# A change to a kernel

A Trainium2 kernel in raw Bass. Each change is traced through the code before it is run; then its result is given, and at the end why.

## The inputs

The reference program's inputs, by name, type and shape:

~~~text
x: float32 [16, 128, 512]
ctx_2048: float32 [16, 128, 512]
L0_xattn_w: float32 [512]
L0_xattn_u: float32 [512]
L0_ffn_gate_w: float32 [8, 512]
L0_ffn_expert_gate_w: float32 [8, 256, 512]
L0_ffn_expert_up_w: float32 [8, 256, 512]
L0_ffn_expert_down_w: float32 [8, 512, 256]
L0_ffn_shared_gate_w: float32 [1024, 512]
L0_ffn_shared_up_w: float32 [1024, 512]
L0_ffn_shared_down_w: float32 [512, 1024]
L0_ffn_shared_expert_gate_w: float32 [1, 512]
~~~

## The kernel

This version passes the check below. Parts that the changes do not touch are left out, as marked.

~~~python
from contextlib import ExitStack
import concourse.bass as bass
from concourse import mybir
F32, F16, I32, U32 = mybir.dt.float32, mybir.dt.float16, mybir.dt.int32, mybir.dt.uint32
ALU, ACT, AX = mybir.AluOpType, mybir.ActivationFunctionType, mybir.AxisListType
ds = bass.ds
P = 128
B, T, H = 16, 128, 512
E, IE, IS, TOPK = 8, 256, 1024, 2
HC = H // P
IC = IE // P
SU = IS // IE
NSLOT = (TOPK * B * T + E * (P - 1)) // P
GUW, DW = HC * 2 * IE, IC * H
UW = GUW + DW
LAG = 2
NX = LAG + 1
NB = 6
SPLIT0 = 1
XS = 1024.0
EPS = 1e-5
RN = E + 1
SHARED, ROUTER = E, E + 1
S_GU, S_D, TANH, KAPPA, YINV = range(5)
HI_LO = [(0, 0), (0, 1), (1, 0)]
WKV0 = E * UW
SH0 = WKV0 + 4 * 2 * H
N_EXP = SU * B
GATHERS = NB
RESULTS = 4
PADS = B * T
LISTS = E * B
XW = H + E
LW = 8
TOP_STEPS, GATE_STEPS, NORM_STEPS, SCALE_STEPS = 3, 1, 3, 10
CONSTS_FIRST, CONSTS, WKVC = 9, 19, 6
LIST_STEPS, ZEROS, PROBS = 5, 8, 4
PART = B - 3
WAIT_STEPS = 5
def wait_from(eng, sem, value):
    if not (isinstance(value, int) and value <= 0):
        eng.wait_ge(sem, value)
def span(ap, start, n):
    return ap[:, start:start + n] if isinstance(start, int) else ap[:, ds(start, n)]
def rows(dram, t):
    return dram[t * P:(t + 1) * P, :] if isinstance(t, int) else dram[ds(t * P, P), :]
SQUARED_IN = [2] + list(range(3, 2 * E - 2, 2))
def squares_of(i):
    return SQUARED_IN.index(i) if i in SQUARED_IN else None
def turns(turn, first=0):
    for i in range(first, B):
        turn(i, None if i < LAG else i - LAG, squares_of(i), squares_of(i - 1), squares_of(i - 2),
             0 if i == SQUARED_IN[0] + 2 else squares_of(i - 3) or None)
class Link:
    def __init__(self, eng, sem):
        self.eng, self.sem, self.n = eng, sem, 0
    def __call__(self, ins):
        self.n += 1
        ins.then_inc(self.sem, 1)
        self.eng.wait_ge(self.sem, self.n)
def build(nc, x, ctx_t, wu, wr, wgu, wd, out):
    ctx = ExitStack()
    with ctx:
        def sb(name, shape, dt=F32):
            return ctx.enter_context(nc.sbuf_tensor(name, shape, dt))
        def bank(name):
            return ctx.enter_context(nc.psum_tensor(name, [P, 512], F32))
        def sems(names):
            return [ctx.enter_context(nc.semaphore(n)) for n in names.split()]
        xn_dram = nc.dram_tensor("xn_rows", (B * T + P, XW), F32).ap()
        ids_dram = nc.dram_tensor("lists", ((LISTS + 1) * P, LW), I32).ap()
# ... lines 72 to 75 left out
        xb, cb = sb("xb", [P, NB * XW]), sb("cb", [P, 2 * H])
        kb, yb, xnb = sb("kb", [P, H]), sb("yb", [P, H]), sb("xnb", [P, H])
# ... lines 78 to 80 left out
        hb = [sb(f"hb{i}", [P, IE]) for i in range(2)]
        hx = [sb(f"hx{i}", [P, 2 * IE], F16) for i in range(2)]
        junk = sb("junk", [P, GUW // 2], mybir.dt.bfloat16)
        ident, ones = sb("ident", [P, P]), sb("ones", [P, P])
        all16, tri16 = sb("all16", [P, P], F16), sb("tri16", [P, P], F16)
        wkvc, wu_sb = sb("wkvc", [P, 8, HC]), sb("wu_sb", [P, 2 * HC])
        wr_raw, wr_hl = sb("wr_raw", [P, HC * RN]), sb("wr_hl", [P, 2, HC * RN], F16)
        st6, mv, nrm = sb("st6", [P, 2, 6]), sb("mv", [P, 2, 2]), sb("nrm", [P, 2, 4])
        mhalf, warm = sb("mhalf", [P, 1]), sb("warm", [P, 1])
        ssq, ssqe = sb("ssq", [P, 2 * SU]), sb("ssqe", [P, 4])
        scw, scf, sci = sb("scw", [P, 2]), sb("scf", [P, 10]), sb("sci", [P, 9], I32)
        scl = sb("scl", [P, (E + 2) * 5])
        lga, mxa, ix8 = sb("lga", [P, B * RN]), sb("mxa", [P, B * 8]), sb("ix8", [P, 8], U32)
        sg = sb("sg", [P, 1])
        chosen = sb("chosen", [P, TOPK])
        gate = sb("gate", [P, B])
        ones2, mask, pos2 = sb("ones2", [P, TOPK, E]), sb("mask", [P, E], F16), sb("pos2", [P, TOPK, E])
        starts, counts, pos = sb("starts", [P, E]), sb("counts", [P, E]), sb("pos", [P, E])
        posf = sb("posf", [P, TOPK])
# ... lines 100 to 105 left out
        def taken(n, at=[0]):
            at[0] += n
            return cb[:, at[0] - n:at[0]]
# ... lines 109 to 117 left out
        KT, YT, XT, LG = bank("KT"), bank("YT"), bank("XT"), bank("LG")
        GU = [bank("GU0"), bank("GU1")]
        HT, DN = bank("HT"), bank("DN")
        small_ld, x_ld, c_ld, e_ld = sems("small_ld x_ld c_ld e_ld")
        sh_ld = sems("sh_ld0 sh_ld1 sh_ld2 sh_ld3")
        sh_gu_hi, sh_gu_lo, sh_d_hi, sh_d_ws, sh_d_lo = sems("sh_gu_hi sh_gu_lo sh_d_hi sh_d_ws sh_d_lo")
        xn_st, out_st = sems("xn_st out_st")
        added, waits_rdy = sems("added0 added1 added2 added3"), sems("waits_rdy")[0]
        consts, tables, tables_act = sems("consts tables tables_act")
        stat1, agg1, norm1, k_rdy, k_t, kp1, exps, v1, v2 = sems(
            "stat1 agg1 norm1 k_rdy k_t kp1 exps v1 v2")
        scans, nd, rcp, ymul, y_rdy, y_t, x1_rdy, stat2, agg2, norm2 = sems(
            "scans nd rcp ymul y_rdy y_t x1_rdy stat2 agg2 norm2")
        xn_rdy, xn_t, x_hi, x_lo, logits, lg_rdy, gate_tanh, top, gated = sems(
            "xn_rdy xn_t x_hi x_lo logits lg_rdy gate_tanh top gated")
        gu, tanh, a1, h_rdy, h_t, h_hi, h_lo, dn, dn_free = sems("gu tanh a1 h_rdy h_t h_hi h_lo dn dn_free")
        sq, sq_sum, sq_red, exponents, scale_step, w_hi, w_ws, w_lo = sems(
            "sq sq_sum sq_red exponents scale_step w_hi w_ws w_lo")
        masked, ranked, listed, scattered, probs_st, weighed, rt, rt_exp, rt_tiles, rt_pos, pads_rdy, may_add = sems(
            "masked ranked listed scattered probs_st weighed rt rt_exp rt_tiles rt_pos pads_rdy may_add")
        ids_zero, ids_zst, ids_ld, ids_f, ids_t, ids_rdy = sems("ids_zero ids_zst ids_ld ids_f ids_t ids_rdy")
        gather = sems("gather0 gather1 gather2 gather3 gather4 gather5")
        g_t, g_hi, g_lo, wr_lo, last_lo, half_rdy, waited = sems("g_t g_hi g_lo wr_lo last_lo half_rdy waited")
        def wkv(t, r, n=1):
            if isinstance(t, int):
                return wall[:, WKV0 + ((t % 2) * 4 + r) * H:WKV0 + ((t % 2) * 4 + r + n) * H]
            return wall[:, ds((t % 2) * (4 * H) + (WKV0 + r * H), n * H)]
        def wkv_chunk(t, r, c):
            off = WKV0 + r * H + c * T
            if isinstance(t, int):
                return wall[:, (t % 2) * 4 * H + off:(t % 2) * 4 * H + off + T]
            return wall[:, ds((t % 2) * (4 * H) + off, T)]
        def part(buf, t):
            return buf[:, (t % 2) * H:(t % 2 + 1) * H] if isinstance(t, int) else buf[:, ds((t % 2) * H, H)]
        def xrow(t):
            return span(xb, (t % NB) * XW, H)
        def xt_row(t, lo):
            return span(xt, (t % NX) * (2 * H) + lo * H, H)
        def split(base, off, n):
            return wall16[:, 2 * base + off:2 * base + off + n] if isinstance(base, int) \
                else wall16[:, ds(base * 2 + off, n)]
        def gate_up(base, lo, c, n=1):
            return split(base, lo * GUW + c * 2 * IE, n * 2 * IE)
        def down(base, lo, c, n=1):
            return split(base, 2 * GUW + lo * DW + c * H, n * H)
        def scale(row, k):
            return span(scl, row * 5 + k, 1)
        def sh_base(s):
            return SH0 + s * UW
        def plain(eng, n):
            if not isinstance(n, int):
                eng.sem_inc(waited, 1)
        block = ctx.enter_context(nc.Block())
        @block.sync
        def _(sp):
            def load_x(t):
                wait_from(sp, out_st, (t - (NB - 1)) * 16)
                wait_from(sp, x_ld, t * 16)
                if t == 3:
                    sp.wait_ge(ids_zst, ZEROS * 16)
                sp.dma_start(xrow(t), rows(x, t)).then_inc(x_ld, 16)
            def load_ctx(t):
                wait_from(sp, y_rdy, t - 1)
                wait_from(sp, c_ld, t * 16)
                sp.dma_start(part(cb, t), rows(ctx_t, t)).then_inc(c_ld, 16)
            def store_xn(t):
                sp.wait_ge(xn_rdy, t + 1)
                sp.dma_start(rows(xn_dram, t)[:, 0:H], xnb[:]).then_inc(xn_st, 16)
            def store_sum(j):
                sp.wait_ge(dn_free, j + 1)
                wait_from(sp, out_st, j * 16)
                sp.dma_start(rows(out, j), xrow(j)).then_inc(out_st, 16)
            def store_probs(k, first, last):
                sp.wait_ge(rt, PROBS * (k + 1))
                sp.dma_start(xn_dram[first * P:last * P, H:XW].rearrange("(t p) e -> p t e", p=P),
                             r_d[:, first * E:last * E].rearrange("p (t e) -> p t e", e=E)).then_inc(probs_st, 16)
            def load_expert(e):
                base = (e + 1) * UW
                wait_from(sp, e_ld, e * 32)
                if e >= 2:
                    sp.wait_ge(sh_gu_lo, SU)
                    sp.wait_ge(sh_d_lo, SU)
                src = (wgu[e], wd[e]) if isinstance(e, int) else tuple(
                    w[ds(e, 1), :, :].rearrange("a p n -> (a p) n") for w in (wgu, wd))
                sp.dma_start(span(wall, base, GUW), src[0]).then_inc(e_ld, 16)
                sp.dma_start(span(wall, base + GUW, DW), src[1]).then_inc(e_ld, 16)
# ... lines 204 to 217 left out
            for r in range(RESULTS):
                sp.dma_start(out[PADS + r * P:PADS + (r + 1) * P, :], zeros).then_inc(ids_zst, 16)
            sp.dma_start(ids_tiles[0:LISTS, :], pad_rows.bitcast(I32)).then_inc(ids_zst, 16)
            sp.dma_start(ids_tiles[LISTS:LISTS + 1, :], pad_rows[0:1, :].bitcast(I32)).then_inc(ids_zst, 16)
            load_expert(0)
            def turn(i, j, sq_e, hi_e, ws_e, lo_e):
# ... lines 224 to 230 left out
                    store_xn(i - 1)
                if j is not None and j > 0:
                    store_sum(j - 1)
                if i + 3 < B:
                    load_x(i + 3)
                if i == B - 1:
                    store_probs(0, 0, PART)
            turns(turn)
            sp.wait_ge(y_rdy, B)
            load_expert(E - 1)
            store_xn(B - 1)
            store_sum(B - LAG - 1)
            store_probs(1, PART, B)
            for j in range(B - LAG, B - 1):
                store_sum(j)
            store_sum(B - 1)
            sp.wait_ge(waits_rdy, WAIT_STEPS)
            for j in range(1, NSLOT):
                for r in range(min(j, RESULTS)):
# ... lines 250 to 261 left out
        def _(pool):
# ... lines 263 to 265 left out
            link(pool.affine_select(out=ident[:], in_=ident[:], compare_op=ALU.not_equal, fill=1.0,
                                    base=0, pattern=[[-1, P]], channel_multiplier=1))
            link(pool.iota(decay[:], [[0, HC], [1, T]], base=0, channel_multiplier=0,
                           allow_small_or_imprecise_dtypes=True))
            for buf in (ssqe, ssq, scf, sci):
                link(pool.memset(buf[:], 0))
            link(pool.memset(mhalf[:], -0.5))
            assert link.n == CONSTS_FIRST
            def other_consts():
                link(pool.memset(all16[:], 1.0))
                link(pool.affine_select(out=tri16[:], in_=all16[:], compare_op=ALU.is_gt, fill=0.0,
                                        base=0, pattern=[[1, P]], channel_multiplier=-1))
                link(pool.iota(toki[:], [[P, B], [0, LW]], base=0, channel_multiplier=1))
                for buf, pattern, channel in ((iota8, [[1, E]], 0), (iotaj, [[1, NSLOT]], 0), (iotap, [[0, 1]], 1),
                                              (starts, [[B * T, E]], 0), (counts, [[B * T, E]], 0),
                                              (own_pads, [[0, (NSLOT + 1) // RESULTS], [P, RESULTS]], 0)):
                    link(pool.iota(buf[:], pattern, base=0, channel_multiplier=channel,
                                   allow_small_or_imprecise_dtypes=True))
                link(pool.iota(less_r[:], [[-1, RESULTS], [0, NSLOT]], base=RESULTS - 1, channel_multiplier=0,
                               allow_small_or_imprecise_dtypes=True))
                assert link.n == CONSTS
                pool.memset(zeros, 0.0).then_inc(ids_zero, 1)
                pool.iota(pad_rows.bitcast(I32), [[1, P], [0, LW]], base=PADS, channel_multiplier=0).then_inc(ids_zero, 1)
            def norm(t, k, stats_rdy, steps, used):
                pool.wait_ge(stats_rdy, t + 1)
                wait_from(pool, used, t)
                nc.gpsimd.tensor_scalar(nrm[:, k, 0:1], mv[:, k, 1:2], EPS, None, ALU.add).then_inc(steps, 1)
                pool.wait_ge(steps, t * NORM_STEPS + 1)
                nc.gpsimd.tensor_tensor(nrm[:, k, 2:3], nrm[:, k, 0:1], mhalf[:], ALU.pow).then_inc(steps, 1)
                pool.wait_ge(steps, t * NORM_STEPS + 2)
                nc.gpsimd.tensor_scalar(nrm[:, k, 3:4], nrm[:, k, 2:3], mv[:, k, 0:1], -1.0, ALU.mult,
                                        ALU.mult).then_inc(steps, 1)
            def first_product(t):
                pool.wait_ge(c_ld, t * 16 + 16)
                pool.wait_ge(exps, t + 1)
                nc.gpsimd.tensor_tensor(wkv(t, 1), wkv(t, 0), part(cb, t), ALU.mult).then_inc(v1, 1)
            def second_product(t):
                nc.gpsimd.tensor_tensor(wkv(t, 3), wkv(t, 2), part(cb, t), ALU.mult).then_inc(v2, 1)
            def quotient(t):
                pool.wait_ge(rcp, t * HC + HC)
                wait_from(pool, y_t, t)
                nc.gpsimd.tensor_tensor(yb[:], wkv(t, 3), wkv(t, 2), ALU.mult).then_inc(ymul, 1)
                pool.wait_ge(ymul, t + 1)
                nc.gpsimd.tensor_scalar(yb[:].rearrange("p (c t) -> p c t", t=T)[:, :, 0:1],
                                        part(cb, t).rearrange("p (c t) -> p c t", t=T)[:, :, 0:1], 1.0, None,
                                        ALU.mult).then_inc(y_rdy, 1)
            def expert_lo(e, k):
                raw = (e + 1) * UW + k * (GUW // 2)
                hi, lo = (gate_up(e * UW, q, 0, HC) if k < 2 else down(e * UW, q, 0, IC) for q in range(2))
                pool.wait_ge(w_ws, e * 3 + k + 1)
                if k < 2:
                    half = GUW // 2
                    hi, lo = split(e * UW, k * half, half), split(e * UW, GUW + k * half, half)
                ins = nc.gpsimd.tensor_tensor(lo, span(wall, raw, GUW // 2), hi, ALU.subtract)
                if k == 2:
                    ins.then_inc(w_lo, 1)
            def scales(k, row):
                base = 0 if isinstance(k, int) and k == 0 else k * SCALE_STEPS + 1
                TS, n = nc.gpsimd.tensor_scalar, 0
                def step(ins, wait=True):
                    nonlocal n
                    n += 1
                    ins.then_inc(scale_step, 1)
                    if wait:
                        pool.wait_ge(scale_step, base + n)
                pool.wait_ge(exponents, k * 3 + 3)
                field = [scf[:, 4 + f:5 + f] for f in range(5)]
                e_gu, e_d, h_gu, h_d, tmp = (scf[:, c:c + 1] for c in (0, 1, 2, 3, 9))
                step(TS(scf[:, 0:4], sci[:, 0:4], 1.0, None, ALU.mult))
                step(TS(scf[:, 4:6], scf[:, 2:4], -1.0, 205.0, ALU.mult, ALU.add), False)
                step(TS(field[TANH], h_gu, 38.0, None, ALU.add), False)
                step(TS(tmp, h_gu, 2.0, 83.0, ALU.mult, ALU.add), False)
                step(TS(field[YINV], e_gu, -84.0, None, ALU.add))
                step(nc.gpsimd.tensor_tensor(field[KAPPA], tmp, e_gu, ALU.subtract), False)
                step(nc.gpsimd.tensor_tensor(field[YINV], field[YINV], h_d, ALU.add))
                step(TS(field[YINV], field[YINV], 0.0, 254.0, ALU.max, ALU.min))
                step(TS(sci[:, 4:9], scf[:, 4:9], float(1 << 23), None, ALU.mult))
                step(pool.tensor_copy(span(scl, row * 5, 5).bitcast(I32), sci[:, 4:9]))
                assert n == SCALE_STEPS
            norm(0, 0, agg1, norm1, k_rdy)
            def scatter(t):
                if t == 0:
                    pool.wait_ge(ids_zst, ZEROS * 16)
                pool.wait_ge(listed, t * LIST_STEPS + LIST_STEPS)
                for k in range(t * TOPK, (t + 1) * TOPK):
                    pool.indirect_dma_start(ids_dram, bass.IndirectOffsetOnAxis(ap=posi[:, k:k + 1], axis=0),
                                            toki[:, t * LW:(t + 1) * LW], None).then_inc(scattered, 16)
            def shared_d_lo(s):
                raw, base = (4 + s) * UW, sh_base(s)
                pool.wait_ge(sh_d_ws, s + 1)
                nc.gpsimd.tensor_tensor(down(base, 1, 0, IC), span(wall, raw + GUW, DW), down(base, 0, 0, IC),
                                        ALU.subtract).then_inc(sh_d_lo, 1)
# ... lines 358 to 374 left out
            def turn(i, j, sq_e, hi_e, ws_e, lo_e):
                if i >= 4:
                    scatter(i - 4)
                pool.wait_ge(nd, i + 1)
                if i >= 3:
                    pool.wait_ge(masked, (i - 2) * 2)
# ... lines 381 to 389 left out
                if lo_e is not None:
                    expert_lo(lo_e, 2)
                if ws_e:
                    expert_lo(ws_e, 0)
                if i + 2 < B:
                    norm(i + 2, 0, agg1, norm1, k_rdy)
                if i == LAG:
                    shared_d_lo(2)
                    shared_d_lo(3)
                if i + 1 < B:
                    first_product(i + 1)
                    second_product(i + 1)
                quotient(i)
                if sq_e is not None:
                    scales(sq_e + 2, sq_e)
            turns(turn, LAG)
            expert_lo(E - 2, 1)
            expert_lo(E - 2, 2)
            norm(B - 1, 1, agg2, norm2, xn_rdy)
            scatter(B - 4)
            for t in range(B - 3, B):
                scatter(t)
# ... lines 412 to 428 left out
            def add_rows(j):
                pool.wait_ge(dn_free, j + (B + 1))
                if j == 0:
                    pool.wait_ge(out_st, 16 * B)
                wait_from(pool, may_add, j)
                pool.indirect_dma_start(out, bass.IndirectOffsetOnAxis(ap=idsa[:, j:j + 1], axis=0), ye[j % RESULTS],
                                        None, compute_op=ALU.add).then_inc(added[j % RESULTS], 16)
            for j in range(GATHERS):
                gather_tile(j)
# ... lines 438 to 443 left out
        def _(act):
            def square(src, junk, n, out1):
                nc.scalar.activation(junk, src, ACT.Square, accum_out=out1).then_inc(sq, 1)
            act.wait_ge(consts, CONSTS_FIRST)
            nc.scalar.activation(warm[:], mhalf[:], ACT.Tanh).then_inc(tables_act, 1)
            act.wait_ge(tables, WKVC)
            nc.scalar.activation(wkvc[:, 6, :], wkvc[:, 5, :], ACT.Exp).then_inc(tables_act, 1)
            act.wait_ge(small_ld, 32)
            square(wr_raw[:], junk[:, 0:HC * RN], HC * RN, ssqe[:, 0:1])
            def first_norm(t):
                act.wait_ge(norm1, (t + 1) * NORM_STEPS)
                wait_from(act, k_t, t)
                nc.scalar.activation(kb[:], xrow(t), ACT.Identity, bias=nrm[:, 0, 3:4],
                                     scale=nrm[:, 0, 2:3]).then_inc(k_rdy, 1)
            def second_norm(t):
                act.wait_ge(norm2, (t + 1) * NORM_STEPS)
                wait_from(act, xn_t, t)
                wait_from(act, xn_st, 16 * t)
                nc.scalar.activation(xnb[:], xrow(t), ACT.Identity, bias=nrm[:, 1, 3:4],
                                     scale=nrm[:, 1, 2:3]).then_inc(xn_rdy, 1)
            def both_exps(t):
                act.wait_ge(kp1, t + 1)
                wait_from(act, ymul, t - 1)
                for c in range(HC):
                    nc.scalar.activation(wkv_chunk(t, 2, c), wkv_chunk(t, 1, c), ACT.Exp, bias=wkvc[:, 4, c:c + 1])
                nc.scalar.activation(wkv(t, 0), wkv(t, 1), ACT.Exp).then_inc(exps, 1)
            def act_hi(t):
                act.wait_ge(xn_t, t + 1)
                if not isinstance(t, int) or t >= NX:
                    act.wait_ge(gu, (t - NX + 1) * SU)
                nc.scalar.activation(xt_row(t, 0), XT[:], ACT.Copy, scale=XS).then_inc(x_hi, 1)
            def router_out(t):
                act.wait_ge(logits, t + 1)
                nc.scalar.activation(lga[:, t * RN:(t + 1) * RN], LG[:, 0:RN], ACT.Copy, scale=scale(ROUTER, YINV)).then_inc(lg_rdy, 1)
                act.wait_ge(lg_rdy, t + 1)
                wait_from(act, gated, t * GATE_STEPS)
                nc.scalar.activation(sg[:], lga[:, t * RN + E:(t + 1) * RN], ACT.Tanh, scale=0.5).then_inc(gate_tanh, 1)
            def probs_exp(k, first, last):
                act.wait_ge(rt, k * PROBS + 1)
                nc.scalar.activation(r_d[:, first * E:last * E], r_d[:, first * E:last * E], ACT.Exp).then_inc(rt_exp, 1)
            def unit_tanh(n, par, row):
                act.wait_ge(gu, n + 1)
                wait_from(act, h_rdy, n - 1)
                plain(act, n)
                nc.scalar.activation(th[par][:], GU[par][:, 0:IE], ACT.Tanh, scale=scale(row, TANH)).then_inc(tanh, 1)
            def unit_hi(n, par):
                act.wait_ge(h_t, n + 1)
                wait_from(act, dn, n - 1)
                nc.scalar.activation(hx[par][:, 0:IE], HT[:, 0:IE], ACT.Copy).then_inc(h_hi, 1)
            def gu_square(s):
                act.wait_ge(sh_ld[s], 32)
                wait_from(act, sq_sum, 1)
                square(span(wall, (4 + s) * UW, GUW), span(wall, sh_base(s), GUW), GUW, ssq[:, s:s + 1])
            def d_square(s):
                square(span(wall, (4 + s) * UW + GUW, DW), span(wall, sh_base(s) + GUW, DW), DW, ssq[:, SU + s:SU + s + 1])
            def shared_gu_hi(s):
                act.wait_ge(scale_step, 2 * SCALE_STEPS + 1)
                nc.scalar.activation(gate_up(sh_base(s), 0, 0, HC), span(wall, (4 + s) * UW, GUW), ACT.Copy,
                                     scale=scale(SHARED, S_GU)).then_inc(sh_gu_hi, 1)
            def shared_d_split(s):
                raw = span(wall, (4 + s) * UW + GUW, DW)
                nc.scalar.activation(down(sh_base(s), 0, 0, IC), raw, ACT.Copy,
                                     scale=scale(SHARED, S_D)).then_inc(sh_d_hi, 1)
                act.wait_ge(sh_d_hi, s + 1)
                nc.scalar.activation(raw, raw, ACT.Copy, scale=scale(SHARED, S_D)).then_inc(sh_d_ws, 1)
            def expert_square(e, k):
                if k == 0:
                    act.wait_ge(e_ld, (e + 1) * 32)
                    act.wait_ge(sq_sum, e + 2)
                act.wait_ge(sq, e * 3 + (2 * SU + 1 + k))
                n = GUW // 2
                square(span(wall, (e + 1) * UW + k * n, n), junk[:], n, ssqe[:, (0, 2, 1)[k]:(0, 2, 1)[k] + 1])
            def expert_piece(e, k):
# ... lines 517 to 521 left out
                if k < 3:
                    hi = split(e * UW, k * half, half) if k < 2 else down(e * UW, 0, 0, IC)
                    nc.scalar.activation(hi, raw, ACT.Copy, scale=scale(e, S_GU if k < 2 else S_D)).then_inc(w_hi, 1)
                else:
                    act.wait_ge(w_hi, e * 3 + (2 + k - 3))
                    nc.scalar.activation(raw, raw, ACT.Copy, scale=scale(e, S_GU if k < 5 else S_D)).then_inc(w_ws, 1)
            first_norm(0)
            both_exps(0)
# ... lines 530 to 535 left out
            act.wait_ge(scale_step, SCALE_STEPS + 1)
            nc.scalar.activation(wr_hl[:, 0, :], wr_raw[:], ACT.Copy, scale=scale(ROUTER, S_GU)).then_inc(w_hi, 1)
            gu_square(2)
            d_square(2)
# ... lines 540 to 548 left out
            shared_d_split(0)
            first_norm(3)
            shared_gu_hi(3)
            def turn(i, j, sq_e, hi_e, ws_e, lo_e):
                n = j * SU
                if j is not None and j > 0:
                    unit_hi(n - 1, 1)
                unit_tanh(n, 0, SHARED)
                router_out(i - 2)
                if i == B - 1:
                    probs_exp(0, 0, PART)
                if i == LAG:
                    shared_d_split(1)
                if sq_e is not None:
                    expert_square(sq_e, 0)
                    expert_square(sq_e, 1)
                unit_hi(n, 0)
                unit_tanh(n + 1, 1, SHARED)
                if sq_e is not None:
                    expert_square(sq_e, 2)
                second_norm(i - 1)
                if i == LAG:
                    shared_d_split(2)
                    shared_d_split(3)
                if i + 1 < B:
                    both_exps(i + 1)
                unit_hi(n + 1, 1)
                unit_tanh(n + 2, 0, SHARED)
                act_hi(i - 1)
                if i + 2 < B:
                    first_norm(i + 2)
                unit_hi(n + 2, 0)
                unit_tanh(n + 3, 1, SHARED)
                if hi_e is not None:
                    for k in range(4):
                        expert_piece(hi_e, k)
                if hi_e == 0:
                    expert_piece(0, 4)
                    expert_piece(0, 5)
# ... lines 588 to 591 left out
            def gathered_hi(j, r):
                act.wait_ge(g_t, j + 1)
                wait_from(act, gu, N_EXP + j - 1)
                nc.scalar.activation(xe[r][:, 0:H], XT[:], ACT.Copy, scale=XS).then_inc(g_hi, 1)
            n = SU * (B - LAG)
            unit_hi(n - 1, 1)
# ... lines 598 to 624 left out
            unit_tanh(n + 3, 1, SHARED)
            def expert_unit(j, r, ahead=True):
                e = act.value_load(span(eidi[0:1, :], j, 1), min_val=0, max_val=E - 1)
                if ahead:
                    gathered_hi(j + 1, 1 - r)
                unit_hi(N_EXP + j - 1, (N_EXP + 1 + r) % 2)
                unit_tanh(N_EXP + j, (N_EXP + r) % 2, e)
# ... lines 632 to 636 left out
        def _(pe):
            def transposes(dst, src, n, done):
                for c in range(n):
                    ins = nc.tensor.transpose(dst[:, c * P:(c + 1) * P], src[:, c * P:(c + 1) * P], ident[:])
                ins.then_inc(done, 1)
            def keys_t(t):
                pe.wait_ge(k_rdy, t + 1)
                wait_from(pe, kp1, t)
                transposes(KT, kb, HC, k_t)
            def y_back(t):
                pe.wait_ge(y_rdy, t + 1)
                wait_from(pe, x1_rdy, t)
                transposes(YT, yb, HC, y_t)
            def xn_t_(t):
                pe.wait_ge(xn_rdy, t + 1)
                wait_from(pe, x_lo, t)
                transposes(XT, xnb, HC, xn_t)
            def router(t, sums_before=None):
                pe.wait_ge(x_lo, t + 1)
                if isinstance(t, int) and t == 0:
                    pe.wait_ge(wr_lo, 1)
# ... lines 658 to 660 left out
                for m in range(3 * HC):
                    c, (xp, wp) = m // 3, HI_LO[m % 3]
                    ins = nc.tensor.matmul(LG[:, 0:RN], span(xt, (t % NX) * (2 * H) + (xp * H + c * P), P),
                                           wr_hl[:, wp, c * RN:(c + 1) * RN], start=m == 0, stop=m == 3 * HC - 1)
                ins.then_inc(logits, 1)
            def sum_squares(k, squares, routed):
                pe.wait_ge(sq, squares)
                wait_from(pe, lg_rdy, routed)
                wait_from(pe, sq_red, k)
                if isinstance(k, int) and k == 1:
                    nc.tensor.matmul(LG[:, 0:2 * SU], ones[:], ssq[:], start=True, stop=True).then_inc(sq_sum, 1)
                    return
                nc.tensor.matmul(LG[:, 0:2], ones[:], ssqe[:, 0:2], start=True, stop=False)
                nc.tensor.matmul(LG[:, 0:2], ones[:], ssqe[:, 2:4], start=False, stop=True).then_inc(sq_sum, 1)
            def ranks(t, routed=None):
                pe.wait_ge(masked, t * 2 + 2)
                pe.wait_ge(lg_rdy, t + 2 if routed is None else routed)
                nc.tensor.matmul(LG[:, 16:16 + E], tri16[:], mask[:], start=True, stop=True)
                nc.tensor.matmul(LG[:, 16 + E:16 + 2 * E], all16[:], mask[:], start=True, stop=True).then_inc(ranked, 1)
            def products(par, lhs, base, first, last):
                for m in range(first, last):
                    c, (xp, wp) = m // 3, HI_LO[m % 3]
                    ins = nc.tensor.matmul(GU[par][:], lhs(xp, c), gate_up(base, wp, c), start=m == 0,
                                           stop=m == 3 * HC - 1)
                return ins
            def hidden_t(n, par):
                pe.wait_ge(h_rdy, n + 1)
                wait_from(pe, h_lo, n)
                transposes(HT, hb[par], IC, h_t)
            def down_products(n, par, base, start, stop, sums):
                pe.wait_ge(h_lo, n + 1)
                if start:
                    wait_from(pe, dn_free, sums)
                for m in range(3 * IC):
                    c, (hp, wp) = m // 3, HI_LO[m % 3]
                    ins = nc.tensor.matmul(DN[:], hx[par][:, hp * IE + c * P:hp * IE + (c + 1) * P],
                                           down(base, wp, c), start=start and m == 0, stop=stop and m == 3 * IC - 1)
                ins.then_inc(dn, 1)
            def unit(n, par, lhs, base, before, between=None, beyond=None):
                wait_from(pe, h_rdy, n - 1)
# ... lines 701 to 711 left out
            def shared_down(j, u):
                return sh_base(u), u == 0, u == SU - 1, j
# ... lines 714 to 754 left out
            def gathered_t(j, r):
                pe.wait_ge(gather[r], 16 * (j // GATHERS + 1) if isinstance(j, int)
                           else ((j - r) // GATHERS) * 16 + 16)
                wait_from(pe, g_lo, j)
                transposes(XT, xg[r], HC, g_t)
            def listed_before(t):
                pe.wait_ge(listed, (t - 1) * LIST_STEPS + 2)
            def third_last_ranks():
                listed_before(B - 3)
                ranks(B - 3, B - 2)
            def last_router():
                router(B - 1)
            def last_ranks():
                listed_before(B - 1)
                ranks(B - 1, B)
# ... lines 770 to 779 left out
            def lists_t():
                pe.wait_ge(ids_f, 1)
                nc.tensor.transpose(KT[:, 0:NSLOT], ids_float, ident[0:NSLOT, 0:NSLOT]).then_inc(ids_t, 1)
# ... lines 783 to 785 left out
            def expert_of(j):
                return pe.value_load(span(eidi[0:1, :], j, 1), min_val=0, max_val=E - 1) * UW
            base_of = []
            def next_slot(j):
                base_of.append(expert_of(j))
                if j > 0:
                    gathered_t(j, j % GATHERS)
            def expert_unit(j, ahead=True):
                r = j % 2
                if j == 4:
                    pe.wait_ge(last_lo, 1)
                before = shared_down(B - 1, SU - 2 + j) if j < 2 else (base_of[j - 2], True, True, j + (B - 2))
                pe.wait_ge(g_lo, j + 1)
                unit(N_EXP + j, r, lambda xp, c: xe[r][:, xp * H + c * P:xp * H + (c + 1) * P], base_of[j], before,
                     (lambda: next_slot(j + 1)) if ahead else None)
# ... lines 801 to 810 left out
        def _(dve):
            TT, STT = nc.vector.tensor_tensor, nc.vector.scalar_tensor_tensor
            def grid(ap):
                return ap.rearrange("p (c t) -> p c t", t=T)
            def keys(t):
                dve.wait_ge(k_t, t + 1)
                wait_from(dve, ymul, t - 1)
                TT(wkv(t, 1), KT[:], growth[:], ALU.subtract).then_inc(kp1, 1)
            def scan_e(t):
                dve.wait_ge(c_ld, t * 16 + 16)
                dve.wait_ge(v1, t + 1)
                nc.vector.tensor_tensor_scan(wkv(t, 0), decay[:], wkv(t, 0), 0.0, ALU.mult, ALU.add).then_inc(scans, 1)
            def scan_ev(t):
                nc.vector.tensor_tensor_scan(wkv(t, 1), decay[:], wkv(t, 1), 0.0, ALU.mult, ALU.add).then_inc(scans, 1)
            def add_now(t):
                dve.wait_ge(scans, t * 2 + 2)
                dve.wait_ge(v2, t + 1)
                now, before = grid(wkv(t, 2, 2))[:, :, 1:T], grid(wkv(t, 0, 2))[:, :, 0:T - 1]
                TT(now, now, before, ALU.add).then_inc(nd, 1)
            def reciprocals(t, first, n):
                if first == 0:
                    dve.wait_ge(nd, t + 1)
                for c in range(first, first + n):
                    a = wkv_chunk(t, 2, c)
                    nc.vector.reciprocal(a, a).then_inc(rcp, 1)
            def read_row(t, k, stat):
                nc.vector.bn_stats(st6[:, k, :], xrow(t)).then_inc(stat, 1)
            def mean_var(t, k, stat, agg, used):
                dve.wait_ge(stat, t + 1)
                wait_from(dve, used, t * NORM_STEPS)
                nc.vector.bn_aggr(mv[:, k, :], st6[:, k, :]).then_inc(agg, 1)
            def first_stats(t):
                dve.wait_ge(x_ld, t * 16 + 16)
                wait_from(dve, agg1, t)
                read_row(t, 0, stat1)
                mean_var(t, 0, stat1, agg1, norm1)
            def residual_and_stats(t):
                dve.wait_ge(y_t, t + 1)
                TT(xrow(t), YT[:], xrow(t), ALU.add).then_inc(x1_rdy, 1)
                dve.wait_ge(x1_rdy, t + 1)
                read_row(t, 1, stat2)
                mean_var(t, 1, stat2, agg2, norm2)
            def act_lo(t):
                dve.wait_ge(x_hi, t + 1)
                STT(xt_row(t, 1), XT[:], XS, xt_row(t, 0), ALU.mult, ALU.subtract).then_inc(x_lo, 1)
            def small_steps(t=None, l=None, k=None):
                TS, base = nc.vector.tensor_scalar, None if l is None else l * LIST_STEPS
                if t is not None:
                    dve.wait_ge(lg_rdy, t + 1)
                    nc.vector.max(mxa[:, t * 8:(t + 1) * 8], lga[:, t * RN:t * RN + E]).then_inc(top, 1)
                if k is not None:
                    if not isinstance(k, int) or k > 0:
                        dve.wait_ge(scale_step, k * SCALE_STEPS + 1)
                    dve.wait_ge(sq_sum, k + 1)
                    if isinstance(k, int) and k == 1:
                        ins = nc.vector.tensor_reduce(scw[:], LG[:, 0:2 * SU].rearrange("p (a s) -> p a s", s=SU),
                                                      AX.X, ALU.max)
                    else:
                        ins = nc.vector.tensor_copy(scw[:], LG[:, 0:2])
                    ins.then_inc(sq_red, 1)
                if l is not None:
                    dve.wait_ge(ranked, l + 1)
                    TT(pos[:], counts[:], LG[:, 16:16 + E], ALU.add).then_inc(listed, 1)
                if t is not None:
                    dve.wait_ge(top, t * TOP_STEPS + 1)
                    nc.vector.max_index(ix8[:], mxa[:, t * 8:(t + 1) * 8], lga[:, t * RN:t * RN + E]).then_inc(top, 1)
                if k is not None:
                    dve.wait_ge(sq_red, k + 1)
                    TS(sci[:, 0:2], scw[:].bitcast(I32), 23, None, ALU.logical_shift_right).then_inc(exponents, 1)
                if l is not None:
                    dve.wait_ge(listed, base + 1)
                    TT(counts[:], counts[:], LG[:, 16 + E:16 + 2 * E], ALU.add).then_inc(listed, 1)
                    TT(pos2[:], ones2[:], pos[:].unsqueeze(1).to_broadcast([P, TOPK, E]), ALU.mult).then_inc(listed, 1)
                if t is not None:
                    dve.wait_ge(gate_tanh, t + 1)
                    TS(span(gate, t, 1), sg[:], 1.0, half_y[:], ALU.add, ALU.mult).then_inc(gated, 1)
                if k is not None:
                    dve.wait_ge(exponents, k * 3 + 1)
                    TS(sci[:, 2:4], sci[:, 0:2], 1, None, ALU.add).then_inc(exponents, 1)
                if l is not None:
                    dve.wait_ge(listed, base + 3)
                    nc.vector.tensor_reduce(posf[:], pos2[:], AX.X, ALU.add).then_inc(listed, 1)
                if k is not None:
                    dve.wait_ge(exponents, k * 3 + 2)
# ... lines 895 to 902 left out
            def choices(t):
                dve.wait_ge(top, t * TOP_STEPS + TOP_STEPS)
                wait_from(dve, listed, t * LIST_STEPS)
                TT(ones2[:], iota8[:].unsqueeze(1).to_broadcast([P, TOPK, E]),
                   chosen[:].unsqueeze(2).to_broadcast([P, TOPK, E]), ALU.is_equal).then_inc(masked, 1)
                dve.wait_ge(masked, t * 2 + 1)
                TT(mask[:], ones2[:, 0, :], ones2[:, 1, :], ALU.add).then_inc(masked, 1)
            def shared_gu_lo(s):
                base = sh_base(s)
                dve.wait_ge(sh_gu_hi, s + 1)
                STT(gate_up(base, 1, 0, HC), span(wall, (4 + s) * UW, GUW), scale(SHARED, S_GU),
                    gate_up(base, 0, 0, HC), ALU.mult, ALU.subtract).then_inc(sh_gu_lo, 1)
# ... lines 915 to 924 left out
            def hidden(n, par, row):
                dve.wait_ge(tanh, n + 1)
                STT(th[par][:], th[par][:], 1.0, GU[par][:, 0:IE], ALU.add, ALU.mult).then_inc(a1, 1)
                dve.wait_ge(a1, n + 1)
                wait_from(dve, h_t, n - 1)
                STT(hb[par][:], th[par][:], scale(row, KAPPA), GU[par][:, IE:2 * IE], ALU.mult,
                    ALU.mult).then_inc(h_rdy, 1)
            def hidden_lo(n, par):
                dve.wait_ge(h_hi, n + 1)
                TT(hx[par][:, IE:2 * IE], HT[:, 0:IE], hx[par][:, 0:IE], ALU.subtract).then_inc(h_lo, 1)
            def accumulate(j):
                dve.wait_ge(gated, j * GATE_STEPS + GATE_STEPS)
                dve.wait_ge(dn, j * SU + SU)
                STT(xrow(j), DN[:], span(gate, j, 1), xrow(j), ALU.mult, ALU.add).then_inc(dn_free, 1)
# ... lines 939 to 980 left out
            shared_gu_lo(1)
            dve.wait_ge(consts, CONSTS)
            def turn(i, j, sq_e, hi_e, ws_e, lo_e):
                n = j * SU
# ... lines 985 to 996 left out
                if i == LAG:
                    shared_gu_lo(2)
                if i + 2 < B:
                    first_stats(i + 2)
                hidden_lo(n, 0)
                if later:
                    accumulate(j - 1)
                if i == B - 1:
                    probabilities(0, 0, PART)
                reciprocals(i, 0, 1)
                hidden(n + 1, 1, SHARED)
                if i == LAG:
                    shared_gu_lo(3)
                if i + 1 < B:
                    keys(i + 1)
                reciprocals(i, 1, 2)
                hidden_lo(n + 1, 1)
                reciprocals(i, 3, 1)
                hidden(n + 2, 0, SHARED)
                act_lo(i - 1)
                if i == 2:
                    dve.wait_ge(scale_step, 2 * SCALE_STEPS + 1)
                    nc.vector.tensor_scalar(half_y[:], scale(SHARED, YINV), 0.5, None, ALU.mult).then_inc(half_rdy, 1)
                    dve.wait_ge(half_rdy, 1)
                small_steps(None if i < 2 else i - 2, None if i < 3 else i - 3, None if sq_e is None else sq_e + 2)
                if i == B - 1:
                    choices(B - 3)
                hidden_lo(n + 2, 0)
                hidden(n + 3, 1, SHARED)
            step = Link(dve, rt)
            def logits_off_max(first, last):
                if first == 0:
                    dve.wait_ge(y_rdy, B - 1)
                dve.wait_ge(top, TOP_STEPS * last)
                n = last - first
                step(TT(r_d[:, first * E:last * E].rearrange("p (t e) -> p t e", e=E),
                        lga[:, first * RN:last * RN].rearrange("p (t e) -> p t e", e=RN)[:, :, 0:E],
                        mxa[:, first * 8:last * 8].rearrange("p (t e) -> p t e", e=8)[:, :, 0:1].to_broadcast([P, n, E]),
                        ALU.subtract))
            def probabilities(k, first, last):
                r3 = r_d[:, first * E:last * E].rearrange("p (t e) -> p t e", e=E)
                dve.wait_ge(rt_exp, k + 1)
                step(nc.vector.tensor_reduce(r_sum[:, first:last], r3, AX.X, ALU.add))
                step(nc.vector.reciprocal(r_inv[:, first:last], r_sum[:, first:last]))
                step(TT(r3, r3, r_inv[:, first:last].unsqueeze(2).to_broadcast([P, last - first, E]), ALU.mult))
                assert step.n == PROBS * (k + 1)
            tile_step = Link(dve, rt_tiles)
            def rows_of_lists():
# ... lines 1045 to 1058 left out
                step(nc.vector.tensor_reduce(r_of[:, 1:2], r_row, AX.X, ALU.add))
                TS(listi[:], r_of[:, 1:2], iotap[:], float(LISTS), ALU.add, ALU.min).then_inc(rt_pos, 1)
            def experts_of_slots():
                step = tile_step
# ... lines 1063 to 1082 left out
            def gathered_lo(j, r):
                dve.wait_ge(g_hi, j + 1)
                STT(xe[r][:, H:2 * H], XT[:], XS, xe[r][:, 0:H], ALU.mult, ALU.subtract).then_inc(g_lo, 1)
# ... lines 1086 to 1128 left out
            def expert_rows(j):
                if j >= RESULTS:
                    dve.wait_ge(added[j % RESULTS], 16 * (j // RESULTS))
                dve.wait_ge(weighed, j + 1)
                dve.wait_ge(dn, j + (N_EXP + 1))
                nc.vector.tensor_scalar(ye[j % RESULTS], DN[:], scale(expert_at[j], YINV), span(wsl, j, 1), ALU.mult,
                                        ALU.mult).then_inc(dn_free, 1)
# ... lines 1136 to 1156 left out
def kernel(**inputs):
# ... lines 1158 to 1160 left out
    def halves(gate, up):
        both = np.stack([gate.reshape(-1, IE, HC, P), up.reshape(-1, IE, HC, P)], axis=1)
        return both.transpose(0, 4, 3, 1, 2).reshape(-1, P, GUW)
    def downs(w):
        return w.reshape(-1, H, IC, P).transpose(0, 3, 2, 1).reshape(-1, P, DW)
# ... lines 1166 to 1180 left out
    aps = {n: nc.dram_tensor(n, v.shape, F32, kind="ExternalInput").ap() for n, v in arrays.items()}
    out = nc.dram_tensor("out", (B * T + RESULTS * P, H), F32, kind="ExternalOutput").ap()
# ... lines 1183 to 1186 left out
~~~

## The check

Each version is built for the chip and then run in the instruction-level simulator with its race detector on. The run must end, and the outputs must be finite and agree with the reference within bounds. A version can fail by a data race, a semaphore race, a deadlock, NaN or inf, wrong values, a read of memory that it has not written, or a refusal by the build. The simulator fills memory that was never written with NaN and refuses most reads of bytes that still belong to an earlier tile.

## Change 1, to the kernel above

~~~diff
--- before.py
+++ after.py
@@ -1,3 +1,4 @@
+import math
 from contextlib import ExitStack
 import concourse.bass as bass
 from concourse import mybir
@@ -19,6 +20,10 @@
 SPLIT0 = 1
 XS = 1024.0
 EPS = 1e-5
+DIV = LAG + 1
+GUESS_SCALE, GUESS_BIAS = -math.log(2) / (1 << 23), 127 * math.log(2) + math.log(2 / 2.0614756908398154)
+DIV_SCALE = 1.0002892772687446
+DIV_BIAS, DIV_ADD = (-0.691182891301668, -1.8095403018701928), (0.9041945157263527, 0.3453715725662169)
 RN = E + 1
 SHARED, ROUTER = E, E + 1
 S_GU, S_D, TANH, KAPPA, YINV = range(5)
@@ -33,7 +38,7 @@
 XW = H + E
 LW = 8
 TOP_STEPS, GATE_STEPS, NORM_STEPS, SCALE_STEPS = 3, 1, 3, 10
-CONSTS_FIRST, CONSTS, WKVC = 9, 19, 6
+CONSTS_FIRST, CONSTS, WKVC = 9, 22, 6
 LIST_STEPS, ZEROS, PROBS = 5, 8, 4
 PART = B - 3
 WAIT_STEPS = 5
@@ -87,6 +92,7 @@
         wr_raw, wr_hl = sb("wr_raw", [P, HC * RN]), sb("wr_hl", [P, 2, HC * RN], F16)
         st6, mv, nrm = sb("st6", [P, 2, 6]), sb("mv", [P, 2, 2]), sb("nrm", [P, 2, 4])
         mhalf, warm = sb("mhalf", [P, 1]), sb("warm", [P, 1])
+        divc = sb("divc", [P, 3])
         ssq, ssqe = sb("ssq", [P, 2 * SU]), sb("ssqe", [P, 4])
         scw, scf, sci = sb("scw", [P, 2]), sb("scf", [P, 10]), sb("sci", [P, 9], I32)
         scl = sb("scl", [P, (E + 2) * 5])
@@ -126,6 +132,7 @@
         consts, tables, tables_act = sems("consts tables tables_act")
         stat1, agg1, norm1, k_rdy, k_t, kp1, exps, v1, v2 = sems(
             "stat1 agg1 norm1 k_rdy k_t kp1 exps v1 v2")
+        guessed, tried, corrected, half_div, y_first = sems("guessed tried corrected half_div y_first")
         scans, nd, rcp, ymul, y_rdy, y_t, x1_rdy, stat2, agg2, norm2 = sems(
             "scans nd rcp ymul y_rdy y_t x1_rdy stat2 agg2 norm2")
         xn_rdy, xn_t, x_hi, x_lo, logits, lg_rdy, gate_tanh, top, gated = sems(
@@ -178,6 +185,7 @@
                 sp.dma_start(xrow(t), rows(x, t)).then_inc(x_ld, 16)
             def load_ctx(t):
                 wait_from(sp, y_rdy, t - 1)
+                wait_from(sp, y_first, t - 1 - DIV)
                 wait_from(sp, c_ld, t * 16)
                 sp.dma_start(part(cb, t), rows(ctx_t, t)).then_inc(c_ld, 16)
             def store_xn(t):
@@ -237,6 +245,7 @@
                     store_probs(0, 0, PART)
             turns(turn)
             sp.wait_ge(y_rdy, B)
+            sp.wait_ge(y_first, B - DIV)
             load_expert(E - 1)
             store_xn(B - 1)
             store_sum(B - LAG - 1)
@@ -272,6 +281,8 @@
             link(pool.memset(mhalf[:], -0.5))
             assert link.n == CONSTS_FIRST
             def other_consts():
+                for k, value in enumerate((GUESS_BIAS, *DIV_BIAS)):
+                    link(pool.memset(divc[:, k:k + 1], value))
                 link(pool.memset(all16[:], 1.0))
                 link(pool.affine_select(out=tri16[:], in_=all16[:], compare_op=ALU.is_gt, fill=0.0,
                                         base=0, pattern=[[1, P]], channel_multiplier=-1))
@@ -309,6 +320,14 @@
                 nc.gpsimd.tensor_scalar(yb[:].rearrange("p (c t) -> p c t", t=T)[:, :, 0:1],
                                         part(cb, t).rearrange("p (c t) -> p c t", t=T)[:, :, 0:1], 1.0, None,
                                         ALU.mult).then_inc(y_rdy, 1)
+            def trial(t):
+                pool.wait_ge(guessed, t - DIV + 1)
+                nc.gpsimd.tensor_tensor(wkv(t, 2), wkv(t, 2), wkv(t, 0), ALU.mult).then_inc(tried, 1)
+                nc.gpsimd.tensor_tensor(wkv(t, 3), wkv(t, 3), wkv(t, 0), ALU.mult).then_inc(ymul, 1)
+                pool.wait_ge(y_t, t)
+                nc.gpsimd.tensor_scalar(yb[:].rearrange("p (c t) -> p c t", t=T)[:, :, 0:1],
+                                        part(cb, t).rearrange("p (c t) -> p c t", t=T)[:, :, 0:1], 1.0, None,
+                                        ALU.mult).then_inc(y_first, 1)
             def expert_lo(e, k):
                 raw = (e + 1) * UW + k * (GUW // 2)
                 hi, lo = (gate_up(e * UW, q, 0, HC) if k < 2 else down(e * UW, q, 0, IC) for q in range(2))
@@ -396,10 +415,13 @@
                 if i == LAG:
                     shared_d_lo(2)
                     shared_d_lo(3)
+                if i >= DIV:
+                    trial(i)
                 if i + 1 < B:
                     first_product(i + 1)
                     second_product(i + 1)
-                quotient(i)
+                if i < DIV:
+                    quotient(i)
                 if sq_e is not None:
                     scales(sq_e + 2, sq_e)
             turns(turn, LAG)
@@ -463,7 +485,7 @@
                                      scale=nrm[:, 1, 2:3]).then_inc(xn_rdy, 1)
             def both_exps(t):
                 act.wait_ge(kp1, t + 1)
-                wait_from(act, ymul, t - 1)
+                wait_from(act, y_rdy, t - 1)
                 for c in range(HC):
                     nc.scalar.activation(wkv_chunk(t, 2, c), wkv_chunk(t, 1, c), ACT.Exp, bias=wkvc[:, 4, c:c + 1])
                 nc.scalar.activation(wkv(t, 0), wkv(t, 1), ACT.Exp).then_inc(exps, 1)
@@ -490,6 +512,16 @@
                 act.wait_ge(h_t, n + 1)
                 wait_from(act, dn, n - 1)
                 nc.scalar.activation(hx[par][:, 0:IE], HT[:, 0:IE], ACT.Copy).then_inc(h_hi, 1)
+            def guess(t):
+                act.wait_ge(nd, t + 1)
+                nc.scalar.activation(wkv(t, 0), wkv(t, 2).bitcast(I32), ACT.Exp, bias=divc[:, 0:1],
+                                     scale=GUESS_SCALE).then_inc(guessed, 1)
+            def correction(t):
+                act.wait_ge(tried, t - DIV + 1)
+                nc.scalar.activation(wkv(t, 1), wkv(t, 2), ACT.Square, bias=divc[:, 1:2],
+                                     scale=DIV_SCALE).then_inc(corrected, 1)
+                nc.scalar.activation(wkv(t, 2), wkv(t, 2), ACT.Square, bias=divc[:, 2:3],
+                                     scale=DIV_SCALE).then_inc(corrected, 1)
             def gu_square(s):
                 act.wait_ge(sh_ld[s], 32)
                 wait_from(act, sq_sum, 1)
@@ -555,6 +587,8 @@
                     unit_hi(n - 1, 1)
                 unit_tanh(n, 0, SHARED)
                 router_out(i - 2)
+                if i >= DIV:
+                    guess(i)
                 if i == B - 1:
                     probs_exp(0, 0, PART)
                 if i == LAG:
@@ -575,6 +609,8 @@
                 unit_hi(n + 1, 1)
                 unit_tanh(n + 2, 0, SHARED)
                 act_hi(i - 1)
+                if i >= DIV:
+                    correction(i)
                 if i + 2 < B:
                     first_norm(i + 2)
                 unit_hi(n + 2, 0)
@@ -645,6 +681,7 @@
                 transposes(KT, kb, HC, k_t)
             def y_back(t):
                 pe.wait_ge(y_rdy, t + 1)
+                wait_from(pe, y_first, t - DIV + 1)
                 wait_from(pe, x1_rdy, t)
                 transposes(YT, yb, HC, y_t)
             def xn_t_(t):
@@ -670,8 +707,7 @@
                 if isinstance(k, int) and k == 1:
                     nc.tensor.matmul(LG[:, 0:2 * SU], ones[:], ssq[:], start=True, stop=True).then_inc(sq_sum, 1)
                     return
-                nc.tensor.matmul(LG[:, 0:2], ones[:], ssqe[:, 0:2], start=True, stop=False)
-                nc.tensor.matmul(LG[:, 0:2], ones[:], ssqe[:, 2:4], start=False, stop=True).then_inc(sq_sum, 1)
+                nc.tensor.matmul(LG[:, 0:4], ones[:], ssqe[:], start=True, stop=True).then_inc(sq_sum, 1)
             def ranks(t, routed=None):
                 pe.wait_ge(masked, t * 2 + 2)
                 pe.wait_ge(lg_rdy, t + 2 if routed is None else routed)
@@ -827,6 +863,14 @@
                 dve.wait_ge(v2, t + 1)
                 now, before = grid(wkv(t, 2, 2))[:, :, 1:T], grid(wkv(t, 0, 2))[:, :, 0:T - 1]
                 TT(now, now, before, ALU.add).then_inc(nd, 1)
+            def divide(t):
+                dve.wait_ge(ymul, t + 1)
+                dve.wait_ge(corrected, (t - DIV) * 2 + 2)
+                STT(wkv(t, 3), wkv(t, 1), DIV_ADD[0], wkv(t, 3), ALU.add, ALU.mult).then_inc(half_div, 1)
+                dve.wait_ge(half_div, t - DIV + 1)
+                dve.wait_ge(y_t, t)
+                STT(grid(yb[:])[:, :, 1:T], grid(wkv(t, 2))[:, :, 1:T], DIV_ADD[1], grid(wkv(t, 3))[:, :, 1:T], ALU.add,
+                    ALU.mult).then_inc(y_rdy, 1)
             def reciprocals(t, first, n):
                 if first == 0:
                     dve.wait_ge(nd, t + 1)
@@ -866,7 +910,7 @@
                         ins = nc.vector.tensor_reduce(scw[:], LG[:, 0:2 * SU].rearrange("p (a s) -> p a s", s=SU),
                                                       AX.X, ALU.max)
                     else:
-                        ins = nc.vector.tensor_copy(scw[:], LG[:, 0:2])
+                        ins = nc.vector.tensor_reduce(scw[:], LG[:, 0:4].rearrange("p (s a) -> p a s", a=2), AX.X, ALU.add)
                     ins.then_inc(sq_red, 1)
                 if l is not None:
                     dve.wait_ge(ranked, l + 1)
@@ -1003,17 +1047,22 @@
                     accumulate(j - 1)
                 if i == B - 1:
                     probabilities(0, 0, PART)
-                reciprocals(i, 0, 1)
+                if i < DIV:
+                    reciprocals(i, 0, 1)
                 hidden(n + 1, 1, SHARED)
                 if i == LAG:
                     shared_gu_lo(3)
                 if i + 1 < B:
                     keys(i + 1)
-                reciprocals(i, 1, 2)
+                if i < DIV:
+                    reciprocals(i, 1, 2)
                 hidden_lo(n + 1, 1)
-                reciprocals(i, 3, 1)
+                if i < DIV:
+                    reciprocals(i, 3, 1)
                 hidden(n + 2, 0, SHARED)
                 act_lo(i - 1)
+                if i >= DIV:
+                    divide(i)
                 if i == 2:
                     dve.wait_ge(scale_step, 2 * SCALE_STEPS + 1)
                     nc.vector.tensor_scalar(half_y[:], scale(SHARED, YINV), 0.5, None, ALU.mult).then_inc(half_rdy, 1)
@@ -1027,6 +1076,7 @@
             def logits_off_max(first, last):
                 if first == 0:
                     dve.wait_ge(y_rdy, B - 1)
+                    dve.wait_ge(y_first, B - 1 - DIV)
                 dve.wait_ge(top, TOP_STEPS * last)
                 n = last - first
                 step(TT(r_d[:, first * E:last * E].rearrange("p (t e) -> p t e", e=E),
~~~

### Trace

1. The hunks in the diff's order.
 - Constants: `DIV = 3`, the polynomial values, `CONSTS` 19 to 22.
 - New SBUF `divc` [128,3]; five semaphores `guessed tried corrected half_div y_first`.
 - SP: `load_ctx` and the wait before `load_expert(E - 1)` also wait on `y_first`.
 - Pool: three linked memsets of `divc`; `trial`, placed before `first_product(i + 1)`; `quotient` only for i < 3.
 - ACT: `both_exps` waits `y_rdy` in place of `ymul`; `guess`, `correction`.
 - PE: `y_back` waits `y_first`; one LG matmul of width 4 replaces two of width 2.
 - DVE: `divide` replaces `reciprocals` for i >= 3; `tensor_reduce` replaces a copy; `logits_off_max` waits `y_first`.

2. Constants. `CONSTS_FIRST` stays 9, and the memsets are inside `other_consts`, so 19 + 3 = 22 satisfies `assert link.n == CONSTS`. Does ACT read `divc` before it is written? `guess(3)` waits `nd >= 4`. DVE reaches turn 3 only after `dve.wait_ge(consts, CONSTS)`, i.e. 22. Each memset incremented `consts`, so the chain covers columns 0 to 2.

3. Arithmetic. With a = 2^e(1+m), its int32 value is (e+127+m)·2^23. `Exp` with `GUESS_SCALE` and `GUESS_BIAS` gives 2^-(e+m)·0.9702. Then r = a·guess = 0.9702·(1+m)·2^-m, from 0.970 to 1.030.
 At r = 1: (1.000289−0.691183)² + 0.904195 = 0.999742; (1.000289−1.809540)² + 0.345372 = 1.000259; the product is 1.00000.
 At r = 1.0298: 1.019058 × 0.952902 = 0.97106, and 1/r = 0.97106.
 Rounding the integer to fp32 only perturbs the guess, and the same stored guess multiplies rows 2 and 3, so it cancels. The scale-and-bias form of ACTIVATE, with [128,1] pointer bias, is what the Trainium skill gives for ScalarE. Bias column 1 pairs with `DIV_ADD[0]`, column 2 with `DIV_ADD[1]`.

4. Rows of the wkv slot, t = 3, slot 1. `guess` overwrites row 0 after `nd >= 4`, so `add_now(3)` has finished reading row 0. `trial(3)` waits `guessed >= 1`, multiplies row 2 (`tried` 1), then row 3 (`ymul` 4). `correction(3)` waits `tried >= 1`, writes row 1 and then row 2. The only readers of rows 1 before that were in `add_now`, closed by `nd`. Pool's second product reads rows 3 and 0, neither written by ACT here. In program order the first Square reads row 2 before the second, which reads the same row, overwrites it; no wait stands between them.

5. `divide(3)` waits `ymul >= 4` and `corrected >= 2`, so both Squares and both products are done. Its first result in row 3 is read back after `half_div >= 1`, as the skill's warning on same-engine read-after-write demands. Tile 9: `ymul` 10, `corrected` 14, `half_div` 7. Tile 15: 16, 26, 13. All match one, two and one increments per tile. Each STT has two SBUF tensors over all 128 partitions, both starting in the same quadrant.

6. Does slot reuse break with the changed waits? `both_exps(5)` waits `y_rdy >= 4`, the end of `divide(3)`. That covers row 0 (read before `ymul`), row 2 and, through `exps`, Pool's writes of rows 1 and 3. `keys(5)` still waits `ymul >= 4`, which does not cover the read of row 1 by `divide(3)`. But that read is DVE's own earlier instruction, and DVE already waited `half_div >= 1` after it.

7. `yb`. DVE writes columns 1:T and Pool column 0 of each chunk, so they are disjoint. Both wait `y_t >= t`, so the preceding transpose is finished. `y_back(3)` waits `y_rdy >= 4` and `y_first >= 1`; for t = 2 the latter is 0 and skipped. Tile 15 gives 16 and 13, with `trial` called 13 times.
 Now `y_rdy` has two incrementers. Can they arrive out of order? Pool's third increment precedes `y_back(2)`; `divide(3)` waits `y_t >= 3`, hence follows it.

8. `cb`. Pool's column copy is now tracked by `y_first`. `load_ctx(5)` reuses tile 3's half and waits `y_first >= 1`, exactly tile 3; `load_ctx(15)` waits 11, tile 13. `logits_off_max` waits 12, tile 14. SP's final wait is 13. `load_expert(E - 1)` overwrites 8·UW = `WKV0` onward; `y_rdy >= 16` means the last wkv reader is finished.

9. Cycles, turn 3. ACT `guess(3)` follows `unit_tanh(n, 0, SHARED)`, and needs `add_now(3)`. The printed DVE turn has `hidden_lo(n, 0)` after the omitted head; the position of `add_now` is in omitted lines, but no printed place after `hidden_lo(n, 0)` contains it.
 Pool reaches `trial(3)` after `norm(5, 0)`, which needs `first_stats(5)`, earlier in DVE turn 3, and `k_rdy >= 5` from ACT turn 2. ACT `correction(3)` sits after `act_hi(2)`; its supplier `trial(3)` needs nothing later from ACT: `y_t >= 3` comes from `y_back(2)`, supplied in turn 2.
 DVE `divide(3)` follows `act_lo(2)`, whose `x_hi` ACT produced just before `correction(3)`. `both_exps(4)` needs `y_rdy >= 3`, a past turn.
 In turn 5, `expert_lo(1, 0)` precedes `trial(5)` and needs `w_ws >= 4`, from piece 3 in ACT turn 4. In turn 6 `expert_lo(1, 2)` needs `w_ws >= 6`; the ACT call for those pieces is in omitted lines. Turn 15 makes the same dependence without `both_exps(16)`. The PE turn is left out, so its exact interleaving is not judged.

10. LG sums. The old group produced ssqe[0]+ssqe[2] and ssqe[1]+ssqe[3]. The new matmul fills columns 0 to 3; `"p (s a) -> p a s"` with a = 2 addresses 2s+a, and summing s gives the same pairs. Column 3 is zeroed by the first constants. Columns 0:4 lie inside the range 0:9 already used by the router and guarded by `lg_rdy`; `ranks` uses 16 and up. `sq_sum` and `sq_red` still increment once. The matmul is a complete start/stop group, and DVE reads PSUM through one tensor operand.

11. Removed `reciprocals`: `rcp` is waited only in `quotient(t)`, up to 12 for t = 2, and 12 increments remain. `divc` adds 12 bytes per partition of data.

12. Weighing. No conflicting access or count mismatch follows from the printed code. The riskiest new access is ACT overwriting rows 0 and 2 of the slot in `both_exps(t)` against the reads of `divide(t - 2)`; `wait_from(act, y_rdy, t - 1)` closes it. The remaining doubt is the PE order in omitted lines. The forecast is a pass.

Verdict before the run: it passes the check (chance of passing: 84 in 100).

### Result

The version passed the check.

## Why change 1 passed

A near version failed with a data race:

~~~text
RaceCondition: Single-core race (core 0)
WRITE(cb) without proper synchronization with prior op READ(cb) which is Pool instruction #326, but this WRITE is only synchronized with Pool instructions through #325.
Prior Instruction I-2571 :  PL TensorScalarPtr wait:S[y_t]>=14 out=[dt.float32@yb_set:[[512, 128], [128, 4]]] in=[dt.float32@cb_set:[[1024, 128], [128, 4]], 1] op0=AluOpType.mult reverse0=False op1=AluOpType.bypass reverse1=False apply_transpose=False is_tensor_scalar_addr=False is_scalar_tensor_tensor=False is_tensor_tensor_scan=False negate_second_output=False  update:S[y_first]++1
[cut]
~~~

From that version to this one:

~~~diff
--- before.py
+++ after.py
@@ -1077,4 +1077,5 @@
                 if first == 0:
                     dve.wait_ge(y_rdy, B - 1)
+                    dve.wait_ge(y_first, B - 1 - DIV)
                 dve.wait_ge(top, TOP_STEPS * last)
                 n = last - first
~~~

The break that the near version shows is in `cb`. For tiles 0 to 2 `quotient` ends with Pool's column copy out of `part(cb, t)`, and that copy increments `y_rdy`, so a wait on `y_rdy` covered it. From tile 3 the change gives `y_rdy` to `divide` on DVE and moves the copy to `trial`, which increments `y_first`. `divide(14)` waits `ymul >= 15`, the Pool product just before the copy, so `y_rdy >= 15` says nothing about the copy itself.

The near version lacked `dve.wait_ge(y_first, B - 1 - DIV)`. Its message names that copy: `wait:S[y_t]>=14`, input `cb`, update `y_first`, Pool #326, with the later write ordered only through #325. That is `trial(14)`: #325 is likely its `ymul` product. The writing instruction is cut from the message; it is likely the subtract of `logits_off_max` into `r_d`, whose place in `cb` stands in left-out lines (`taken` hands out parts of `cb`). The added wait asks for 15 − 3 = 12; tile t brings `y_first` to t − 2, so tile 14 gives 12.

The deciding rule comes from the message and the code: a write on one compute engine over bytes that another compute engine reads must wait on a count that the prior reader itself, or a later instruction ordered behind it, raises.

On a chip. No chip run of this version is shown, and a pass in the simulator leaves that open.

The trace in hindsight. The forecast was right. Step 8 decided it: it gives `logits_off_max` the value 12 for tile 14, which matches the near version's race, though it does not say that `y_rdy` stopped covering the copy. The last step ranked the reuse of the wkv slot as riskier. It also sets the overwrite of row 0 against the reads of `divide(t - 2)`, which reads only rows 1 to 3; the reads of row 0 to be covered are those of `trial(t - 2)`, and `y_rdy` covers them because `divide` waits on `ymul`.

Step 4 is false in "The only readers of rows 1 before that were in `add_now`": `both_exps` reads row 1 through `wkv_chunk(t, 1, c)` and `wkv(t, 1)`, and `scan_ev` reads it too. Both are ordered ahead through `exps`, `v1`, `scans` and `nd`, so the conclusion stands.

Step 9 rested partly on left-out lines, among them the PE turn and the place of `add_now`. The pass settles for the simulator that no deadlock arises there.

To carry over. When a buffer's last read moves to an instruction that raises a new semaphore, list every later writer of that buffer, including views carved out of it for other data, and check that each is ordered behind the new count of the last tile it overwrites, by its own wait or through other waits.
